# Layer 0 aggregation: self-loop folded into the diagonal adjacency block, z read straight from PSUM for most tiles, degree and residual arithmetic reworked

A Trainium2 kernel in raw Bass, reviewed for correctness before it was run.

## The reference

~~~python
import numpy as np
import jax
import jax.numpy as jnp
def _softmax(x, axis=-1):
    return jax.nn.softmax(x, axis=axis)
def _gelu(x):
    return jax.nn.gelu(x, approximate=True)
def _silu(x):
    return jax.nn.silu(x)
def _sigmoid(x):
    return jax.nn.sigmoid(x)
def _layernorm(x, axis=-1, eps=1e-05):
    m = jnp.mean(x, axis=axis, keepdims=True)
    v = jnp.var(x, axis=axis, keepdims=True)
    return (x - m) / jnp.sqrt(v + eps)
def _scatter_add(tgt, idx, src, axis=0):
    return tgt.at[idx].add(src)
def _segment_sum(src, seg, n):
    return jax.ops.segment_sum(src, seg, n)
kernel_name = 'mk_adj_resnorm_d2_adj_r2_045272'
def setup_inputs(seed: int=0):
    np.random.seed(seed)
    _w = jnp.asarray
    def _rec_inputs():
        import jax
        import jax.numpy as jnp
        _gk = jax.random.key(seed)
        x = 4.136e-05 + 0.9999 * jax.random.normal(jax.random.fold_in(_gk, 1), (4096, 256), jnp.float32)
        _w = (1.0 + jnp.arange(4096, dtype=jnp.float32)) ** (-0.5)
        _w = _w / _w.mean()
        _pij = jnp.clip(0.000488281 * _w[:, None] * _w[None, :], 0.0, 1.0)
        _a = jax.random.uniform(jax.random.fold_in(_gk, 2), (4096, 4096)) < _pij
        _a = jnp.logical_or(_a, jnp.swapaxes(_a, -1, -2))
        _af = _a.astype(jnp.float32)
        adj = _af
        return (x, adj)
    x, adj = _rec_inputs()
    def _L0_gnn_setup():
        import jax, jax.numpy as jnp
        import numpy as np
        N = 8192
        D_IN = 256
        D_OUT = 256
        AVG_DEG = 32.0
        key = jax.random.key(seed)
        k1, k2, k3, k4 = jax.random.split(key, 4)
        p = AVG_DEG / N
        adjacency = (jax.random.uniform(k1, (N, N)) < p).astype(jnp.float32)
        adjacency = jnp.maximum(adjacency, adjacency.T)
        node_degree = jnp.sum(adjacency, axis=1, keepdims=True) + 1.0
        x = jax.random.normal(k2, (N, D_IN), dtype=jnp.float32)
        W = jax.random.normal(k3, (D_IN, D_OUT), dtype=jnp.float32) * (1.0 / np.sqrt(D_IN))
        b = jax.random.normal(k4, (D_OUT,), dtype=jnp.float32) * 0.01
        return {'x': x, 'adjacency': adjacency, 'node_degree': node_degree, 'W': W, 'b': b}
    _L0_gnn_all = _L0_gnn_setup()
    _L0_gnn_in = {k: v for k, v in _L0_gnn_all.items() if k in ('W', 'b')}
    del _L0_gnn_all
    def _L1_gnn_setup():
        import jax, jax.numpy as jnp
        import numpy as np
        N = 3072
        D_IN = 256
        D_OUT = 256
        DENSITY = 0.005
        key = jax.random.key(seed)
        ks = jax.random.split(key, 12)
        x = jax.random.normal(ks[0], (N, D_IN), dtype=jnp.float32)
        adj_a = (jax.random.uniform(ks[1], (N, N)) < DENSITY).astype(jnp.float32)
        adj_b = (jax.random.uniform(ks[2], (N, N)) < DENSITY).astype(jnp.float32)
        W_sa = jax.random.normal(ks[3], (D_IN, D_OUT), dtype=jnp.float32) * (1.414 / np.sqrt(D_IN + D_OUT))
        a_sa = jax.random.normal(ks[4], (1, 2 * D_OUT), dtype=jnp.float32) * (1.414 / np.sqrt(1 + 2 * D_OUT))
        stdv = 1.0 / np.sqrt(D_OUT)
        W_gcnb = jax.random.uniform(ks[5], (D_IN, D_OUT), minval=-stdv, maxval=stdv, dtype=jnp.float32)
        b_gcnb = jax.random.uniform(ks[6], (D_OUT,), minval=-stdv, maxval=stdv, dtype=jnp.float32)
        s = 1.0 / np.sqrt(2 * D_IN)
        Wa = jax.random.uniform(ks[7], (1, 2 * D_IN), minval=-s, maxval=s, dtype=jnp.float32)
        ba = jax.random.uniform(ks[8], (1,), minval=-s, maxval=s, dtype=jnp.float32)
        Wb = jax.random.uniform(ks[9], (1, 2 * D_IN), minval=-s, maxval=s, dtype=jnp.float32)
        bb = jax.random.uniform(ks[10], (1,), minval=-s, maxval=s, dtype=jnp.float32)
        return {'x': x, 'adj_a': adj_a, 'adj_b': adj_b, 'W_sa': W_sa, 'a_sa': a_sa, 'W_gcnb': W_gcnb, 'b_gcnb': b_gcnb, 'Wa': Wa, 'ba': ba, 'Wb': Wb, 'bb': bb}
    _L1_gnn_all = _L1_gnn_setup()
    _L1_gnn_in = {k: v for k, v in _L1_gnn_all.items() if k in ('W_sa', 'a_sa', 'W_gcnb', 'b_gcnb', 'Wa', 'ba', 'Wb', 'bb')}
    del _L1_gnn_all
    return {'x': x, 'adj': adj, 'L0_gnn_W': _L0_gnn_in['W'], 'L0_gnn_b': _L0_gnn_in['b'], 'L1_gnn_W_sa': _L1_gnn_in['W_sa'], 'L1_gnn_a_sa': _L1_gnn_in['a_sa'], 'L1_gnn_W_gcnb': _L1_gnn_in['W_gcnb'], 'L1_gnn_b_gcnb': _L1_gnn_in['b_gcnb'], 'L1_gnn_Wa': _L1_gnn_in['Wa'], 'L1_gnn_ba': _L1_gnn_in['ba'], 'L1_gnn_Wb': _L1_gnn_in['Wb'], 'L1_gnn_bb': _L1_gnn_in['bb']}
def reference(x, adj, L0_gnn_W, L0_gnn_b, L1_gnn_W_sa, L1_gnn_a_sa, L1_gnn_W_gcnb, L1_gnn_b_gcnb, L1_gnn_Wa, L1_gnn_ba, L1_gnn_Wb, L1_gnn_bb):
    import jax
    import jax.numpy as jnp
    def _L0_gnn_ref(x, adjacency, node_degree, W, b):
        import jax, jax.numpy as jnp
        import numpy as np
        N = 8192
        D_IN = 256
        D_OUT = 256
        AVG_DEG = 32.0
        n = adjacency.shape[0]
        a_hat = adjacency + jnp.eye(n, dtype=adjacency.dtype)
        dinv = jax.lax.rsqrt(node_degree)
        a_norm = dinv * a_hat * dinv
        pooled = a_norm @ x + x
        return jax.nn.relu(pooled @ W + b)
    def _L1_gnn_ref(x, adj_a, adj_b, W_sa, a_sa, W_gcnb, b_gcnb, Wa, ba, Wb, bb):
        import jax, jax.numpy as jnp
        import numpy as np
        N = 3072
        D_IN = 256
        D_OUT = 256
        DENSITY = 0.005
        type_sum_a = adj_a @ x
        type_sum_b = adj_b @ x
        attn_a = jax.nn.sigmoid(jnp.concatenate([type_sum_a, x], axis=1) @ Wa.T + ba)
        attn_b = jax.nn.sigmoid(jnp.concatenate([type_sum_b, x], axis=1) @ Wb.T + bb)
        h = x @ W_sa
        Hd = h.shape[1]
        s_left = h @ a_sa[0, :Hd]
        s_right = h @ a_sa[0, Hd:]
        scores = s_left[:, None] + s_right[None, :]
        e = jnp.where(adj_a != 0, jnp.exp(-jax.nn.leaky_relu(scores, 0.01)), 0.0)
        attn = e / (jnp.sum(e, axis=1, keepdims=True) + 1e-05)
        x_a = attn @ h
        x_b = adj_b @ (x @ W_gcnb) + b_gcnb
        return jax.nn.sigmoid(attn_a * x_a + attn_b * x_b)
    deg = jnp.maximum((adj != 0).astype(jnp.float32).sum(-1), 1.0)
    x = _layernorm(x + _L0_gnn_ref(x, adj, deg[..., None], L0_gnn_W, L0_gnn_b), axis=-1)
    x = _layernorm(x + _L1_gnn_ref(x, adj, adj, L1_gnn_W_sa, L1_gnn_a_sa, L1_gnn_W_gcnb, L1_gnn_b_gcnb, L1_gnn_Wa, L1_gnn_ba, L1_gnn_Wb, L1_gnn_bb), axis=-1)
    return x
_drawn_inputs = setup_inputs
def setup_inputs(seed=0):
    import zlib
    import numpy as np
    out = dict(_drawn_inputs(seed))
    spreads = {}
    factors = {'L0_gnn_b': 8.0, 'L1_gnn_b_gcnb': 8.0}
    for name, (base, spread) in spreads.items():
        noise = np.random.default_rng([zlib.crc32(name.encode()), seed]).standard_normal(out[name].shape)
        drawn = base * np.exp(spread * noise) if base else spread * noise
        out[name] = jnp.asarray(drawn.astype(out[name].dtype))
    for name, factor in factors.items():
        out[name] = (out[name] * factor).astype(out[name].dtype)
    return out
~~~

## The kernel before

This version passed the check below.

Parts that the change does not touch are left out, as marked.

~~~python
from contextlib import ExitStack
import numpy as np
import concourse.bass as bass
from concourse import mybir
ALU = mybir.AluOpType
ACT = mybir.ActivationFunctionType
AX = mybir.AxisListType.X
F32, F16, F8 = mybir.dt.float32, mybir.dt.float16, mybir.dt.float8e4
U8 = mybir.dt.uint8
RMAX = bass.bass_isa.ReduceOp.max
RADD = bass.bass_isa.ReduceOp.add
P = 128
N = 4096
D = 256
T = N // P
KD = D // P
PW = 256
NPAN = N // PW
NQ = NPAN // 2
PT = 4
SJ = 2
GS = T // SJ
NSTRIP = NQ * GS
RING = 6
SLOTS = 3
ZACT = 10
ZLAG = 12
OUTER = 16
WTS = 12
WTS_AT = 8
WARM = 20
CH = 8
NCH = T // CH
YC = D + 1
GC = D + 2
HC = D + 1
NEX = 4
ROW = 272
WG = GC + NEX
WC = WG + D
EPS = 1e-5
F16_TOP = 32768.0
KAPPA = 16384.0
MU = 16384.0
X1S = 1024.0
PROJ = X1S * D ** 0.5
SLOPE = 0.01
EDGE, NONE = 8, 128
EDGE_VAL = 2.0 ** -6
XCUT = (0, 2, 4, 8, 16, 24, 32)
X1RING = 4
ER = 4
PER_PAIR = 4 * 5
BASE = 16512
O_X = 0
O_Z = O_X + T * 2 * ROW * 2
O_Y = O_Z + T * 2 * ROW * 2
O_C = O_Y + T * 2 * ROW * 2
O_S = O_C + SLOTS * 2 * T * PW
O_L1 = O_S + 4 * CH * PW * 4
O_PERS = O_L1 + 16384
TOP = 229344 - BASE
class Steps:
    def __init__(self, eng, sem):
        self.eng, self.sem, self.n, self.base = eng, sem, 0, 0
    def then(self, ins):
        ins.then_inc(self.sem, 1)
        self.n += 1
    def sync(self):
        self.eng.wait_ge(self.sem, self.n + self.base)
def build(nc, x, adj, W0, b0, Wsa, asa, Wg, bg, Wa, ba, Wb, bb, out):
    def at(name, shape, dt, off):
        size = int(np.prod(shape[1:])) * mybir.dt.size(dt)
        assert off + size <= TOP, (name, off + size, TOP)
# ... lines 75 to 79 left out
            t = at(name, shape, dt, self.off)
            self.off += -(-int(np.prod(shape[1:])) * mybir.dt.size(dt) // 32) * 32
            assert self.off <= self.end, (name, self.off, self.end)
            return t
    xs = at("xs", [P, T, ROW], F32, O_X)
    fa = at("fa", [P, T, 2, ROW], F16, O_X)
    zf = at("zf", [P, T, ROW], F32, O_Z)
    fb = at("fb", [P, T, 2, ROW], F16, O_Z)
    y = at("y", [P, T, 2, ROW], F16, O_Y)
    codes = at("codes", [P, SLOTS, 2, T, PW], U8, O_C)
    strip = at("strip", [P, RING, SJ, 2 * PW], F32, O_S)
    em = [at(f"em{m}", [P, 2, T, PW], F16, (O_C, O_Y)[m]) for m in range(2)]
    pan = at("pan", [P, 2, T, PW], U8, O_C + 2 * 2 * T * PW)
    ec = at("ec", [P, ER, CH, PW], F32, O_S)
    area = Area(O_S + RING * SJ * 2 * PW * 4, O_L1)
    x1 = area("x1", [P, X1RING, D], F32)
    x1t = area("x1t", [P, 2, 2, D], F16)
    zb = area("zb", [P, 2, D], F32)
    wabs = at("wabs", [P, KD, D], F32, O_S + RING * SJ * 2 * PW * 4)
    area = Area(O_L1, O_PERS)
    wsq = area("wsq", [P, KD, WC], F32)
    asab = area("asab", [P, 2 * D], F32)
    wsum = area("wsum", [P, WC], F32)
    wp = area("wp", [P, KD, WC], F32)
# ... lines 104 to 134 left out
    column = lambda n=1: (lambda a: slice(a[0], a[-1] + 1))([next(col) for _ in range(n)])
    XM, BAB = column(len(XCUT) - 1), column(2)
    XMX, XALL, XG, SX, K64 = (column() for _ in range(5))
    TMP, WMX, WN, AL, IAL, WS = (column() for _ in range(6))
    INVA, HINVA, EXS, QSC, QB = (column() for _ in range(5))
    NM, NMAX, WZ, MH, E8 = (column() for _ in range(5))
    BN, MV, VE, RS, SHIFT, DEG, REC = (
        slice(0, 6), slice(6, 8), slice(8, 9), slice(9, 10), slice(10, 11), slice(11, 12), slice(12, 13))
    ATT, TH, D2, RE2, CE = (slice(10, 12), slice(12, 14), slice(14, 15), slice(15, 16), slice(16, 17))
    a8d = nc.dram_tensor("a8_scratch", [NPAN, P, T, PW], U8)
    x1d = nc.dram_tensor("x1_scratch", [N, D], F32)
    sld = nc.dram_tensor("sl_scratch", [N], F32)
    sl0d = nc.dram_tensor("sl0_scratch", [2 * PW], F32)
    with ExitStack() as ctx:
        ps = ctx.enter_context(nc.psum_tensor("ps", [P, 8, 512], F32))
        block_sem = lambda name: ctx.enter_context(nc.semaphore(name))
        S = {}
        for name in (
            "wts_in", "w0_in", "wsq_ready", "wsum_ready", "wnorm_ready", "alpha_pow",
            "const_ready", "xmax_part", "xmax_all", "wabs_ready", "wz_all", "sx_ready", "cast_act", "cast_dve",
            "xt_done", "xt_ready", "z_done", "zf_act", "zf_dve", "yhi_ready", "ylo_ready", "acc_done", "zb_ready",
            "r_ready", "stat_ready", "rstd_ready",
            "shift_ready", "x1_ready", "x1t_done", "x1t_ready", "x1t_lo_ready", "wps_ready", "proj_done",
            "ghi_ready", "q_ready", "qa_ready", "hhi_ready", "hlo_ready", "glo_ready", "nsr_ready",
            "nsr_max", "nmax_ready", "arg_ready", "rr_ready", "sl_ready", "slt_done", "slrow_ready", "sl_out",
            "sl0_out", "ex_ready", "alpha_ready", "relu_ready", "exp_done", "ehigh_ready", "elow_ready",
            "asum_done", "esum_done", "gates_ready", "tanh_ready", "w_ready", "gated_ready", "attend_done",
# ... lines 162 to 169 left out
        XTP = lambda t: ps[:, 4 + t % 2, 0:D]
        ZP = lambda t: ps[:, 6 + t % 2, 0:D]
        ACC = lambda n: ps[:, n % PT, 0:YC]
        U = lambda n: ps[:, n % PT, 0:D]
        BG = lambda n: ps[:, 4 + n % 2, 0:WG]
        BH, BT = ps[:, 6, 0:D], ps[:, 7, 0:D]
        PA = lambda t: ps[:, t % 4, :]
        PH = lambda t: ps[:, 4 + t % 4, :]
        x_view = x.rearrange("(t p) d -> p t d", p=P)
        adj_view = adj.rearrange("(j p) c -> p j c", p=P)
        on_act = lambda s: s % 2 == 0
        def casts_until(s):
            mine = sum(on_act(i) for i in range(s + 1))
            return mine, s + 1 - mine
        def z_is_copied(eng, t):
            eng.wait_ge(*((S["zf_act"], t + 1) if t < ZACT else (S["zf_dve"], t + 1 - ZACT)))
        def gate(eng, sem, value, passed):
            eng.wait_ge(sem, value)
            eng.sem_inc(S[passed], 1)
        block = ctx.enter_context(nc.Block())
        @block.sync
        def _(sp):
            def load_weights():
                kp = lambda a, c: a.rearrange("o (s k p) -> s p (o k)", s=2, p=P)[c]
                sp.dma_start(wp[:, :, 0:D], Wg.rearrange("(k p) d -> p k d", p=P)).then_inc(S["wts_in"], 16)
                sp.dma_start(wp[:, :, WG:WC], Wsa.rearrange("(k p) d -> p k d", p=P)).then_inc(S["wts_in"], 16)
                with nc.allow_non_contiguous_dma(reason="256 weights, one column each"):
                    for c, (a, s) in enumerate(((Wa, 0), (Wb, 0), (Wa, 1), (Wb, 1))):
                        sp.dma_start(wp[:, :, D + c], kp(a, s)).then_inc(S["wts_in"], 16)
                sp.dma_start(asab[:], asa.rearrange("o d -> (o d)").partition_broadcast(P)).then_inc(S["wts_in"], 16)
                sp.dma_start(b0b[:], b0.partition_broadcast(P)).then_inc(S["wts_in"], 16)
                sp.dma_start(bgb[:], bg.partition_broadcast(P)).then_inc(S["wts_in"], 16)
                sp.dma_start(sc[:, BAB.start:BAB.start + 1], ba.partition_broadcast(P)).then_inc(S["wts_in"], 16)
                sp.dma_start(sc[:, BAB.start + 1:BAB.stop], bb.partition_broadcast(P)).then_inc(S["wts_in"], 16)
            def codes_when_cast(qq):
                for sem, n in zip(("cast_act", "cast_dve"), casts_until(qq * GS + GS - 1)):
                    sp.wait_ge(S[sem], n)
                for h in range(2):
                    sp.dma_start(a8d[2 * qq + h], codes[:, qq % SLOTS, h]).then_inc(codes_out[qq % SLOTS], 16)
            sp.dma_start(xs[:, 0:XCUT[1], 0:D], x_view[:, 0:XCUT[1], :]).then_inc(x_in[0], 16)
            sp.dma_start(w0[:], W0.rearrange("(k p) d -> p k d", p=P)).then_inc(S["w0_in"], 16)
# ... lines 211 to 213 left out
            for s in range(NSTRIP):
                if s >= RING:
                    sp.wait_ge(S["cast_act" if on_act(s - RING) else "cast_dve"],
                               casts_until(s - RING)[0 if on_act(s - RING) else 1])
                qq, g = s // GS, s % GS
# ... lines 219 to 224 left out
            last = (NQ - 3) % SLOTS
            sp.wait_ge(S["acc_done"], PT * (NQ - 2))
            for slot in (0, last):
                sp.wait_ge(codes_out[slot], 32 * len(range(slot, NQ - 2, SLOTS)))
            for m in range(2):
                sp.dma_start(pan[:, m], a8d[m]).then_inc(panel_in[m], 16)
            sp.wait_ge(S["ex_ready"], PT)
            with nc.allow_non_contiguous_dma(reason="512 values, once"):
                for m in range(2):
# ... lines 234 to 246 left out
            for c in range(SLOTS):
                sp.wait_ge(codes_out[c], 32 * len(range(c, NQ, SLOTS)))
            def sp_panel(s, k, m):
                gate(sp, S["relu_ready"], s * NCH + NCH, "passed_sp")
# ... lines 251 to 272 left out
        def _(pool):
            pool.memset(ident[:], 0.0).then_inc(S["pool_step"], 1)
            pool.wait_ge(S["pool_step"], 1)
            pool.affine_select(out=ident[:], in_=ident[:], compare_op=ALU.not_equal, fill=1.0, base=0,
                               pattern=[[-1, P]], channel_multiplier=1).then_inc(S["const_ready"], 1)
            pool.wait_ge(S["const_ready"], 2)
            pool.wait_ge(S["wabs_ready"], 1)
            pool.partition_all_reduce(wabs[:, 1, :], wabs[:, 0, :], P, RADD).then_inc(S["wz_all"], 1)
            pool.wait_ge(S["xmax_part"], 1)
            pool.partition_all_reduce(sc[:, XALL], sc[:, XMX], P, RMAX).then_inc(S["xmax_all"], 1)
            pool.wait_ge(S["wsq_ready"], 1)
            pool.partition_all_reduce(wsum[:], wsq[:, 1, :], P, RADD).then_inc(S["wsum_ready"], 1)
            pool.wait_ge(S["wnorm_ready"], 1)
            pool.tensor_tensor(sc[:, WN], sc[:, WMX], sc[:, MH], ALU.pow).then_inc(S["alpha_pow"], 1)
            pool.wait_ge(S["wts_in"], 16 * (WTS - 1))
            def z_with_bias(n):
                if n >= 2:
                    pool.wait_ge(S["r_ready"], n - 1)
                z_is_copied(pool, n)
                pool.tensor_tensor(zb[:, n % 2, :], zf[:, n, 0:D], b0b[:], ALU.add).then_inc(S["zb_ready"], 1)
            for n in range(2):
                z_with_bias(n)
            for n in range(T):
                ln = lnst[:, n % 2, :]
                pool.wait_ge(S["stat_ready"], n + 1)
                pool.tensor_tensor(ln[:, RS], ln[:, VE], sc[:, MH], ALU.pow).then_inc(S["rstd_ready"], 1)
                pool.wait_ge(S["rstd_ready"], n + 1)
                pool.tensor_scalar(ln[:, SHIFT], ln[:, RS], ln[:, 6:7], -1.0, ALU.mult, ALU.mult
                                   ).then_inc(S["shift_ready"], 1)
                if n + 2 < T:
                    z_with_bias(n + 2)
            pool.wait_ge(S["nsr_max"], 1)
            pool.partition_all_reduce(sc[:, NMAX], sc[:, NM], P, RMAX).then_inc(S["nmax_ready"], 1)
            def pool_rstd(t, e):
                gate(pool, S["ystat_ready"], t + 1, "passed_pool")
                pool.tensor_tensor(sc1[:, e, RS], sc1[:, e, VE], sc[:, MH], ALU.pow
                                   ).then_inc(S["yrstd_ready"], 1)
            with pool.Fori(0, T // 2) as k:
                for e in range(2):
                    pool_rstd(k * 2 + e, e)
        def cast_waits(eng, s):
            qq = s // GS
            eng.wait_ge(strip_in[s % RING], 16 * (s // RING + 1))
            if qq >= SLOTS:
                eng.wait_ge(S["acc_done"], PT * (qq - SLOTS + 1))
                eng.wait_ge(codes_out[qq % SLOTS], 32 * (qq // SLOTS))
        def codes_of(s):
            return codes[:, s // GS % SLOTS, :, s % GS * SJ:(s % GS + 1) * SJ, :].rearrange("p h j i -> p j h i")
        strip_of = lambda s: strip[:, s % RING].rearrange("p j (h i) -> p j h i", i=PW)
        def split_at(t):
            upto = lambda i: 0 if i < ZACT else min(i - 1, 2 * (i - ZACT) + 2)
            return range(upto(t - 1), T if t == T else upto(t))
        ACT_CASTS = [s for s in range(NSTRIP) if on_act(s)]
        DVE_CASTS = [s for s in range(NSTRIP) if not on_act(s)]
        @block.scalar
        def _(act):
            todo = iter(ACT_CASTS)
            def cast(count):
                for s in [next(todo) for _ in range(count)]:
                    cast_waits(act, s)
                    act.activation(codes_of(s), strip_of(s), ACT.Copy, scale=float(EDGE - NONE),
                                   bias=float(NONE)).then_inc(S["cast_act"], 1)
            def xt_copy(t):
                act.wait_ge(S["xt_done"], t + 1)
                if t >= 2:
                    act.wait_ge(S["z_done"], t - 1)
                act.copy(xt[:, t % 2, :], XTP(t)).then_inc(S["xt_ready"], 1)
            def z_copy(t):
                act.wait_ge(S["z_done"], t + 1)
                act.copy(zf[:, t, 0:D], ZP(t)).then_inc(S["zf_act"], 1)
            def y_hi(t):
                z_is_copied(act, t)
                if t == 0:
                    act.wait_ge(S["sx_ready"], 1)
                act.activation(y[:, t, 0, 0:D], zf[:, t, 0:D], ACT.Copy, scale=sc[:, SX]).then_inc(S["yhi_ready"], 1)
            for t in range(T):
                xt_copy(t)
                if 1 <= t <= ZACT:
                    z_copy(t - 1)
                for i in split_at(t):
                    y_hi(i)
                if 9 <= t < 25 and t % 2 == 1:
                    cast(1)
            for t in split_at(T):
                y_hi(t)
            def normalize(n):
                act.wait_ge(S["shift_ready"], n + 1)
                act.activation(x1[:, n % X1RING, :], x1[:, n % X1RING, :], ACT.Identity, scale=lnst[:, n % 2, RS],
                               bias=lnst[:, n % 2, SHIFT]).then_inc(S["x1_ready"], 1)
            def x1t_copy(n):
                t = n
                act.wait_ge(S["x1t_done"], n + 1)
                if n >= 2:
                    act.wait_ge(S["proj_done"], n - 1)
                act.activation(x1t[:, n % 2, 0, :], BT, ACT.Copy, scale=X1S).then_inc(S["x1t_ready"], 1)
                act.wait_ge(S["x1_ready"], n + 1)
                act.dma_start(x1d[t * P:(t + 1) * P, :], x1[:, n % X1RING, :]).then_inc(x1_out[n % X1RING], 16)
            def proj_copies(n):
# ... lines 371 to 374 left out
                act.activation(q[:, t:t + 1], BG(n)[:, GC + 3:WG], ACT.Exp, scale=sc[:, QSC], bias=sc[:, QB]
                               ).then_inc(S["q_ready"], 1)
                act.activation(ex[:, t, :], BG(n)[:, GC:WG], ACT.Copy, scale=sc[:, EXS]).then_inc(S["ex_ready"], 1)
                act.activation(fa[:, t, 0, 0:GC], BG(n)[:, 0:GC], ACT.Copy, scale=1.0 / PROJ
                               ).then_inc(S["ghi_ready"], 1)
                act.wait_ge(S["q_ready"], n + 1)
                act.activation(qa[:, t:t + 1], q[:, t:t + 1], ACT.Copy, scale=1.0 / PROJ).then_inc(S["qa_ready"], 1)
                act.wait_ge(S["qa_ready"], n + 1)
                act.activation(fb[:, t, 0, 0:D], BH, ACT.Copy, scale=qa[:, t:t + 1]).then_inc(S["hhi_ready"], 1)
            cast(4)
            normalize(0)
# ... lines 386 to 429 left out
            def gated(t, e):
                gate(act, S["gates_ready"], t + 1, "passed_act")
                gate(act, S["w_ready"], t + 1, "passed_act")
                act.activation(wb[:, e, :], w[:, e, :], ACT.Copy, scale=sc1[:, e, 11:12]).then_inc(S["gated_ready"], 1)
            def sigmoid(t, e):
                gate(act, S["attend_done"], t + 1, "passed_act")
                act.activation(sg[:, e, :], w[:, e, :], ACT.Tanh, scale=0.5).then_inc(S["sigmoid_ready"], 1)
            def act_panel(s, m):
                gates(s * 2, m, 0)
# ... lines 439 to 447 left out
                sigmoid(s * 2 + 1, 1)
            act.wait_ge(S["acc_done"], T)
            for c in range(SLOTS):
                act.wait_ge(codes_out[c], 32 * len(range(c, NQ, SLOTS)))
            for c in range(NCH):
                e_chunk(0, 0, c)
                if c == 0:
                    act.wait_ge(S["arg_ready"], 1)
                    act.activation(rr[:], tb[:], ACT.Exp, scale=-1.0).then_inc(S["rr_ready"], 1)
            for e in range(2):
                gates(e, 0, e)
# ... lines 459 to 472 left out
                sigmoid(T - 2 + e, e)
        @block.vector
        def _(dve):
            st = Steps(dve, S["dve_step"])
            todo = iter(DVE_CASTS)
            dve.memset(sc[:, MH], -0.5)
            dve.memset(y[:, :, 0, D:YC], 1.0)
            dve.memset(y[:, :, 1, D:YC], 0.0)
            dve.memset(sc[:, E8], EDGE * (1 - SLOPE)).then_inc(S["const_ready"], 1)
            def cast(count):
                for s in [next(todo) for _ in range(count)]:
                    cast_waits(dve, s)
                    dve.tensor_scalar(codes_of(s), strip_of(s), float(EDGE - NONE), float(NONE),
                                      ALU.mult, ALU.add).then_inc(S["cast_dve"], 1)
            def x_max(c):
                t0, t1 = XCUT[c], XCUT[c + 1]
                dve.wait_ge(x_in[c], 16)
                st.then(dve.tensor_reduce(sc[:, c:c + 1], xs[:, t0:t1, 0:D], mybir.AxisListType.XY, ALU.max,
                                          apply_absolute_value=True))
            def z_copy(t):
                dve.wait_ge(S["z_done"], t + 1)
                dve.tensor_copy(zf[:, t, 0:D], ZP(t)).then_inc(S["zf_dve"], 1)
            def z_bound():
                dve.wait_ge(S["w0_in"], 16)
                st.then(dve.scalar_tensor_tensor(out=wabs[:], in0=w0[:], scalar=-1.0, in1=w0[:], op0=ALU.mult,
                                                 op1=ALU.max))
                st.sync()
                dve.tensor_tensor(wabs[:, 0, :], wabs[:, 0, :], wabs[:, 1, :], ALU.add).then_inc(S["wabs_ready"], 1)
            def z_scale():
                dve.wait_ge(S["wz_all"], 1)
# ... lines 503 to 507 left out
                st.then(dve.tensor_scalar(sc[:, XG], sc[:, TMP], 1.0 / F16_TOP, None, ALU.mult))
                st.sync()
                st.then(dve.tensor_scalar(sc[:, K64], sc[:, XG], 1.0 / EDGE_VAL, None, ALU.mult))
                dve.reciprocal(sc[:, SX], sc[:, XG]).then_inc(S["sx_ready"], 1)
                dve.wait_ge(S["sx_ready"], 1)
            def y_lo(t):
                dve.wait_ge(S["yhi_ready"], t + 1)
                dve.scalar_tensor_tensor(out=y[:, t, 1, 0:D], in0=zf[:, t, 0:D], scalar=sc[:, SX],
                                         in1=y[:, t, 0, 0:D], op0=ALU.mult, op1=ALU.subtract
                                         ).then_inc(S["ylo_ready"], 1)
            def weight_column(k, c):
                dve.wait_ge(S["wts_in"], 16 * (WTS - 1))
                st.then(dve.scalar_tensor_tensor(out=wsum[:, 0:D], in0=wp[:, k, WG:WC], scalar=1.0,
                                                 in1=asab[:, c * D:(c + 1) * D], op0=ALU.mult, op1=ALU.mult,
                                                 accum_out=wp[:, k, GC + 2 + c:GC + 3 + c]))
                st.sync()
            def weight_squares():
                flat = lambda a: a.rearrange("p k c -> p (k c)")
                st.then(dve.tensor_tensor(flat(wsq[:]), flat(wp[:]), flat(wp[:]), ALU.mult))
                st.sync()
                dve.tensor_tensor(wsq[:, 1, :], wsq[:, 0, :], wsq[:, 1, :], ALU.add).then_inc(S["wsq_ready"], 1)
            def weight_norm():
                dve.wait_ge(S["wsum_ready"], 1)
                st.then(dve.tensor_reduce(sc[:, TMP], wsum[:], AX, ALU.max))
                st.sync()
                dve.tensor_scalar(sc[:, WMX], sc[:, TMP], 1e-30, None, ALU.max).then_inc(S["wnorm_ready"], 1)
            def weight_scale():
                dve.wait_ge(S["alpha_pow"], 1)
# ... lines 536 to 543 left out
                st.then(dve.tensor_scalar(sc[:, QB], sc[:, IAL], -SLOPE * F16_TOP, None, ALU.mult))
                dve.tensor_scalar(sc[:, INVA], sc[:, IAL], 1.0 / EDGE_VAL, None, ALU.mult).then_inc(S["alpha_ready"], 1)
            def weight_parts(part):
                st.sync()
                if part == 0:
                    st.then(dve.tensor_scalar(wps[:, :, 0, :], wp[:], sc[:, WS], None, ALU.mult))
                else:
                    dve.scalar_tensor_tensor(out=wps[:, :, 1, :], in0=wp[:], scalar=sc[:, WS], in1=wps[:, :, 0, :],
                                             op0=ALU.mult, op1=ALU.subtract).then_inc(S["wps_ready"], 1)
            z_bound()
            for c in range(len(XCUT) - 1):
                x_max(c)
            st.sync()
            dve.tensor_reduce(sc[:, XMX], sc[:, XM], AX, ALU.max).then_inc(S["xmax_part"], 1)
            z_scale()
            for t in range(ZACT, T):
                z_copy(t)
                for i in split_at(t):
                    y_lo(i)
                if 10 <= t < 26 and t % 2 == 0:
                    cast(1)
                if 18 <= t < 22:
                    weight_column((t - 18) // 2, t % 2)
                if t == 22:
                    weight_squares()
                if t == 26:
                    weight_norm()
                if t == 28:
                    weight_scale()
                if t in (29, 30):
                    weight_parts(t - 29)
            for t in split_at(T):
                y_lo(t)
            def g_lo(n):
                t = n
                dve.wait_ge(S["ghi_ready"], n + 1)
                dve.scalar_tensor_tensor(out=fa[:, t, 1, 0:GC], in0=BG(n)[:, 0:GC], scalar=1.0 / PROJ,
                                         in1=fa[:, t, 0, 0:GC], op0=ALU.mult, op1=ALU.subtract
                                         ).then_inc(S["glo_ready"], 1)
# ... lines 583 to 592 left out
                                         ).then_inc(S["x1t_lo_ready"], 1)
            def degree(n):
                ln = lnst[:, n % 2, :]
                dve.wait_ge(S["acc_done"], n + 1)
                if n >= 2:
                    dve.wait_ge(S["x1_ready"], n - 1)
                st.then(dve.tensor_scalar(ln[:, DEG], ps[:, n % PT, D:YC], 1.0 / EDGE_VAL, 1.0, ALU.mult, ALU.max))
                st.then(dve.scalar_tensor_tensor(out=U(n), in0=U(n), scalar=sc[:, K64], in1=zf[:, n, 0:D],
                                                 op0=ALU.mult, op1=ALU.add))
                st.sync()
                st.then(dve.reciprocal(ln[:, REC], ln[:, DEG]))
            def residual(n):
                ln = lnst[:, n % 2, :]
                st.sync()
                dve.wait_ge(S["zb_ready"], n + 1)
                dve.scalar_tensor_tensor(out=U(n), in0=U(n), scalar=ln[:, REC], in1=zb[:, n % 2, :], op0=ALU.mult,
                                         op1=ALU.add).then_inc(S["r_ready"], 1)
                if n >= X1RING:
                    dve.wait_ge(x1_out[n % X1RING], 16 * (n // X1RING))
                    dve.wait_ge(S["x1t_done"], n - X1RING + 1)
                dve.wait_ge(S["r_ready"], n + 1)
                st.then(dve.scalar_tensor_tensor(out=x1[:, n % X1RING, :], in0=U(n), scalar=0.0,
                                                 in1=xs[:, n, 0:D], op0=ALU.max, op1=ALU.add))
            def stats(n):
# ... lines 617 to 621 left out
                st.sync()
                dve.tensor_scalar(ln[:, VE], ln[:, 7:8], EPS, None, ALU.add).then_inc(S["stat_ready"], 1)
            def head(n):
                degree(n)
                residual(n)
                stats(n)
            def parts_lo(n):
                g_lo(n)
                h_lo(n)
            cast(2)
            head(0)
            cast(2)
            head(1)
            cast(2)
            x1t_lo(0)
            head(2)
            cast(2)
            head(3)
            parts_lo(0)
# ... lines 641 to 648 left out
            for n in range(PT + 2, T + 3):
# ... lines 650 to 652 left out
                if n == T + 2:
                    dve.wait_ge(S["ex_ready"], T)
                    dve.tensor_scalar(nsr[:], ex[:, :, 3], -1.0, None, ALU.mult).then_inc(S["nsr_ready"], 1)
                    dve.wait_ge(S["nsr_ready"], 1)
                    dve.tensor_reduce(sc[:, NM], nsr[:], AX, ALU.max).then_inc(S["nsr_max"], 1)
                    dve.tensor_copy(slc[:], ex[:, :, 2]).then_inc(S["sl_ready"], 1)
                g_lo(n - 3)
# ... lines 660 to 663 left out
                if n - 2 < T:
                    x1t_lo(n - 2)
                if n - 1 < T:
                    stats(n - 1)
                if more:
                    cast(2)
            assert next(todo, None) is None
            st.then(dve.tensor_scalar(sr8[:], ex[:, :, 3], float(EDGE), None, ALU.add))
            for m in range(2):
                dve.wait_ge(slb_in[m], 16)
            dve.wait_ge(S["nmax_ready"], 1)
            st.then(dve.tensor_scalar(slb[:], slb[:], sc[:, NMAX], None, ALU.min))
            for sem, n in zip(("cast_act", "cast_dve"), casts_until(NSTRIP - 1)):
                dve.wait_ge(S[sem], n)
            st.sync()
            def row_factors():
# ... lines 680 to 692 left out
                dve.scalar_tensor_tensor(out=fb[:, :, 1, D], in0=q[:], scalar=KAPPA, in1=fb[:, :, 0, D],
                                         op0=ALU.mult, op1=ALU.subtract).then_inc(S["hlo_ready"], 1)
                st.sync()
                dve.tensor_tensor(tb[:], tb[:], ta[:], ALU.add).then_inc(S["arg_ready"], 1)
            def denominators():
                dve.wait_ge(S["rr_ready"], 1)
                st.then(dve.tensor_scalar(rden[:], rr[:], 1.0 / (MU * KAPPA), None, ALU.mult))
                st.then(dve.tensor_scalar(rnum[:], rr[:], sc[:, IAL], 1.0 / MU, ALU.mult, ALU.mult))
                st.sync()
            def relu_chunk(s, slot, c, first=False):
                if not first:
                    gate(dve, S["elow_ready"], s * NCH + c + 1 - ER, "passed_dve")
# ... lines 705 to 714 left out
            def low_chunk(s, slot, c):
                gate(dve, S["ehigh_ready"], s * NCH + c + 1, "passed_dve")
                rows = slice(c * CH, (c + 1) * CH)
                dve.scalar_tensor_tensor(out=em[slot][:, 1, rows, :], in0=ec[:, c % ER], scalar=MU,
                                         in1=em[slot][:, 0, rows, :], op0=ALU.mult, op1=ALU.subtract
                                         ).then_inc(S["elow_ready"], 1)
            def panel_waits(slot, nth):
                gate(dve, panel_in[slot], nth * 16, "passed_dve")
                gate(dve, slb_in[slot], nth * 16, "passed_dve")
            def epi_w(t, m, e):
                gate(dve, S["gates_ready"], t + 1, "passed_dve")
                dve.scalar_tensor_tensor(out=w[:, e, :], in0=PA(m * 2 + e)[:, 0:D], scalar=sc[:, INVA], in1=bgb[:],
                                         op0=ALU.mult, op1=ALU.add).then_inc(S["w_ready"], 1)
            def epi_attend(t, m, e):
                s1 = sc1[:, e, :]
# ... lines 730 to 739 left out
                dve.scalar_tensor_tensor(out=w[:, e, :], in0=h[:, 0:D], scalar=s1[:, CE],
                                         in1=wb[:, e, :], op0=ALU.mult, op1=ALU.add).then_inc(S["attend_done"], 1)
            def epi_sum(t, e, nth):
                s1 = sc1[:, e, :]
                gate(dve, S["sigmoid_ready"], t + 1, "passed_dve")
# ... lines 745 to 753 left out
            def epi_norm(t, e, nth, first=False):
# ... lines 755 to 758 left out
                dve.tensor_scalar(ot[:, e, :], sg[:, e, :], s1[:, 6:7], s1[:, RS], ALU.subtract, ALU.mult
                                  ).then_inc(S["out_ready"], 1)
            def panel_step(s, m, nth, first=False):
                n = 1 - m
                a, b = s * 2, s * 2 + 1
                panel_waits(n, nth)
                relu_chunk(s + 1, n, 0)
                epi_norm(a - 1, 1, s, first)
# ... lines 767 to 815 left out
        def _(pe):
            pe.wait_ge(S["const_ready"], 2)
            for _ in range(WARM):
                pe.transpose(ps[:, 4, 0:P], ident[:], ident[:])
            def xt_step(t):
                c = max(i for i, t0 in enumerate(XCUT) if t0 <= t)
                pe.wait_ge(x_in[c], 16)
                if t >= 2:
                    pe.wait_ge(S["xt_ready"], t - 1)
                for k in range(KD):
                    mm = pe.transpose(XTP(t)[:, k * P:(k + 1) * P], xs[:, t, k * P:(k + 1) * P], ident[:])
                mm.then_inc(S["xt_done"], 1)
            def z_step(t):
                pe.wait_ge(S["xt_ready"], t + 1)
                if t == 0:
                    pe.wait_ge(S["w0_in"], 16)
                if t >= 2:
                    z_is_copied(pe, t - 2)
                for k in range(KD):
                    mm = pe.matmul(ZP(t), xt[:, t % 2, k * P:(k + 1) * P], w0[:, k, :], start=(k == 0),
                                   stop=(k == KD - 1))
                mm.then_inc(S["z_done"], 1)
            def rows_cast(qq, jb):
                strip_nr = qq * GS + jb // SJ
                mine = 0 if on_act(strip_nr) else 1
                pe.wait_ge(S[("cast_act", "cast_dve")[mine]], casts_until(strip_nr)[mine])
            def sum_rows(n, j0, j1):
                qq, h, e = n // PT, n % PT // 2, n % 2
                for jb in range(j0, j1):
                    if jb % SJ == 0 and n % PT == 0:
                        rows_cast(qq, jb)
                    for part in range(2):
                        mm = pe.matmul(ACC(n), codes[:, qq % SLOTS, h, jb, e * P:(e + 1) * P].bitcast(F8),
                                       y[:, jb, part, 0:YC], start=(jb == 0 and part == 0),
                                       stop=(jb == T - 1 and part == 1))
                if j1 == T:
                    mm.then_inc(S["acc_done"], 1)
            def pass0_rows(jb):
                pe.wait_ge(S["ylo_ready"], jb + 1)
                for n in range(PT):
                    sum_rows(n, jb, jb + 1)
            def t_step(n):
                pe.wait_ge(S["x1_ready"], n + 1)
                if n >= 1:
                    pe.wait_ge(S["x1t_lo_ready"], n)
                else:
                    z_is_copied(pe, T - 1)
                for k in range(KD):
                    mm = pe.transpose(BT[:, k * P:(k + 1) * P], x1[:, n % X1RING, k * P:(k + 1) * P], ident[:])
                mm.then_inc(S["x1t_done"], 1)
            def p_step(n):
                pe.wait_ge(S["x1t_lo_ready"], n + 1)
                if n == 0:
# ... lines 869 to 873 left out
                for b, c0, c1 in ((BG(n), 0, WG), (BH, WG, WC)):
                    for k in range(KD):
                        for x_part, w_part in ((0, 0), (0, 1), (1, 0)):
                            mm = pe.matmul(b, x1t[:, n % 2, x_part, k * P:(k + 1) * P],
                                           wps[:, k, w_part, c0:c1], start=(k == 0 and x_part + w_part == 0),
                                           stop=(k == KD - 1 and x_part == 1))
                mm.then_inc(S["proj_done"], 1)
            for t in range(T + 1):
                if t < T:
# ... lines 883 to 885 left out
                if 0 <= t - 1 - ZLAG < OUTER:
                    pass0_rows(t - 1 - ZLAG)
            pe.wait_ge(S["ylo_ready"], T)
            for n in range(PT):
                sum_rows(n, OUTER, T)
# ... lines 891 to 893 left out
            def sum_tile(n, between):
                pe.wait_ge(S["stat_ready"], n - PT + 1)
                for i in range(4):
                    sum_rows(n, i * T // 4, (i + 1) * T // 4)
# ... lines 898 to 931 left out
            pe.wait_ge(S["sl_ready"], 1)
            pe.transpose(ps[0:T, 7, 0:P], slc[:], ident[:]).then_inc(S["slt_done"], 1)
            pe.wait_ge(S["glo_ready"], T)
            a_rows(0, 0, 29, T).then_inc(S["asum_done"], 1)
# ... lines 936 to 978 left out
_INS = ['x', 'adj', 'L0_gnn_W', 'L0_gnn_b', 'L1_gnn_W_sa', 'L1_gnn_a_sa', 'L1_gnn_W_gcnb', 'L1_gnn_b_gcnb',
        'L1_gnn_Wa', 'L1_gnn_ba', 'L1_gnn_Wb', 'L1_gnn_bb']
def kernel(**inputs):
# ... lines 982 to 987 left out
    for name in _INS:
        a = _np.ascontiguousarray(inputs[name])
        arrays[f"in_{name}_dram"] = a
        args.append(nc.dram_tensor(f"in_{name}_dram", a.shape, _mybir.dt.from_np(a.dtype), kind="ExternalInput").ap())
    o = nc.dram_tensor("out_0_dram", (N, D), _mybir.dt.float32, kind="ExternalOutput").ap()
# ... lines 993 to 996 left out
~~~

## The change

The change takes the layer-0 self-loop off the vector and pool engines. The diagonal 128x128 block of each column tile is copied into an eight-deep ring `dg` with the identity added in fp8, so the PE accumulates (A+I)z and the count deg+1 directly. Only the first 14 z tiles are then kept in `zf`; later ones are split into high and low halves straight out of PSUM. The pool's `z_with_bias` and the vector engine's `z_copy` disappear, and the epilogue becomes one multiply by `RK` plus the bias.

~~~diff
--- before.py
+++ after.py
@@ -17,15 +17,17 @@
 PW = 256
 NPAN = N // PW
 NQ = NPAN // 2
 PT = 4
+DRING = 2 * PT
 SJ = 2
 GS = T // SJ
 NSTRIP = NQ * GS
 RING = 6
 SLOTS = 3
-ZACT = 10
-ZLAG = 12
+ZACT = 14
+SPLIT = 2
+ZLAG = 14
 OUTER = 16
 WTS = 12
 WTS_AT = 8
 WARM = 20
@@ -82,9 +84,9 @@
             assert self.off <= self.end, (name, self.off, self.end)
             return t
     xs = at("xs", [P, T, ROW], F32, O_X)
     fa = at("fa", [P, T, 2, ROW], F16, O_X)
-    zf = at("zf", [P, T, ROW], F32, O_Z)
+    zf = at("zf", [P, ZACT, D], F32, O_Z)
     fb = at("fb", [P, T, 2, ROW], F16, O_Z)
     y = at("y", [P, T, 2, ROW], F16, O_Y)
     codes = at("codes", [P, SLOTS, 2, T, PW], U8, O_C)
     strip = at("strip", [P, RING, SJ, 2 * PW], F32, O_S)
@@ -93,9 +95,10 @@
     ec = at("ec", [P, ER, CH, PW], F32, O_S)
     area = Area(O_S + RING * SJ * 2 * PW * 4, O_L1)
     x1 = area("x1", [P, X1RING, D], F32)
     x1t = area("x1t", [P, 2, 2, D], F16)
-    zb = area("zb", [P, 2, D], F32)
+    dg = area("dg", [P, DRING, P], U8)
+    eye = area("eye", [P, P], F32)
     wabs = at("wabs", [P, KD, D], F32, O_S + RING * SJ * 2 * PW * 4)
     area = Area(O_L1, O_PERS)
     wsq = area("wsq", [P, KD, WC], F32)
     asab = area("asab", [P, 2 * D], F32)
@@ -137,10 +140,10 @@
     XMX, XALL, XG, SX, K64 = (column() for _ in range(5))
     TMP, WMX, WN, AL, IAL, WS = (column() for _ in range(6))
     INVA, HINVA, EXS, QSC, QB = (column() for _ in range(5))
     NM, NMAX, WZ, MH, E8 = (column() for _ in range(5))
-    BN, MV, VE, RS, SHIFT, DEG, REC = (
-        slice(0, 6), slice(6, 8), slice(8, 9), slice(9, 10), slice(10, 11), slice(11, 12), slice(12, 13))
+    BN, MV, VE, RS, SHIFT, DEG, REC, RK = (
+        slice(0, 6), slice(6, 8), slice(8, 9), slice(9, 10), slice(10, 11), slice(11, 12), slice(12, 13), slice(13, 14))
     ATT, TH, D2, RE2, CE = (slice(10, 12), slice(12, 14), slice(14, 15), slice(15, 16), slice(16, 17))
     a8d = nc.dram_tensor("a8_scratch", [NPAN, P, T, PW], U8)
     x1d = nc.dram_tensor("x1_scratch", [N, D], F32)
     sld = nc.dram_tensor("sl_scratch", [N], F32)
@@ -151,9 +154,9 @@
         S = {}
         for name in (
             "wts_in", "w0_in", "wsq_ready", "wsum_ready", "wnorm_ready", "alpha_pow",
             "const_ready", "xmax_part", "xmax_all", "wabs_ready", "wz_all", "sx_ready", "cast_act", "cast_dve",
-            "xt_done", "xt_ready", "z_done", "zf_act", "zf_dve", "yhi_ready", "ylo_ready", "acc_done", "zb_ready",
+            "xt_done", "xt_ready", "z_done", "zf_act", "yhi_ready", "ylo_ready", "eye_ready", "diag_ready", "acc_done",
             "r_ready", "stat_ready", "rstd_ready",
             "shift_ready", "x1_ready", "x1t_done", "x1t_ready", "x1t_lo_ready", "wps_ready", "proj_done",
             "ghi_ready", "q_ready", "qa_ready", "hhi_ready", "hlo_ready", "glo_ready", "nsr_ready",
             "nsr_max", "nmax_ready", "arg_ready", "rr_ready", "sl_ready", "slt_done", "slrow_ready", "sl_out",
@@ -180,10 +183,10 @@
         on_act = lambda s: s % 2 == 0
         def casts_until(s):
             mine = sum(on_act(i) for i in range(s + 1))
             return mine, s + 1 - mine
-        def z_is_copied(eng, t):
-            eng.wait_ge(*((S["zf_act"], t + 1) if t < ZACT else (S["zf_dve"], t + 1 - ZACT)))
+        def z_is_taken(eng, t):
+            eng.wait_ge(*((S["zf_act"], t + 1) if t < ZACT else (S["ylo_ready"], nth_split[t])))
         def gate(eng, sem, value, passed):
             eng.wait_ge(sem, value)
             eng.sem_inc(S[passed], 1)
         block = ctx.enter_context(nc.Block())
@@ -283,25 +286,15 @@
             pool.wait_ge(S["wsq_ready"], 1)
             pool.partition_all_reduce(wsum[:], wsq[:, 1, :], P, RADD).then_inc(S["wsum_ready"], 1)
             pool.wait_ge(S["wnorm_ready"], 1)
             pool.tensor_tensor(sc[:, WN], sc[:, WMX], sc[:, MH], ALU.pow).then_inc(S["alpha_pow"], 1)
-            pool.wait_ge(S["wts_in"], 16 * (WTS - 1))
-            def z_with_bias(n):
-                if n >= 2:
-                    pool.wait_ge(S["r_ready"], n - 1)
-                z_is_copied(pool, n)
-                pool.tensor_tensor(zb[:, n % 2, :], zf[:, n, 0:D], b0b[:], ALU.add).then_inc(S["zb_ready"], 1)
-            for n in range(2):
-                z_with_bias(n)
             for n in range(T):
                 ln = lnst[:, n % 2, :]
                 pool.wait_ge(S["stat_ready"], n + 1)
                 pool.tensor_tensor(ln[:, RS], ln[:, VE], sc[:, MH], ALU.pow).then_inc(S["rstd_ready"], 1)
                 pool.wait_ge(S["rstd_ready"], n + 1)
                 pool.tensor_scalar(ln[:, SHIFT], ln[:, RS], ln[:, 6:7], -1.0, ALU.mult, ALU.mult
                                    ).then_inc(S["shift_ready"], 1)
-                if n + 2 < T:
-                    z_with_bias(n + 2)
             pool.wait_ge(S["nsr_max"], 1)
             pool.partition_all_reduce(sc[:, NMAX], sc[:, NM], P, RMAX).then_inc(S["nmax_ready"], 1)
             def pool_rstd(t, e):
                 gate(pool, S["ystat_ready"], t + 1, "passed_pool")
@@ -319,10 +312,12 @@
         def codes_of(s):
             return codes[:, s // GS % SLOTS, :, s % GS * SJ:(s % GS + 1) * SJ, :].rearrange("p h j i -> p j h i")
         strip_of = lambda s: strip[:, s % RING].rearrange("p j (h i) -> p j h i", i=PW)
         def split_at(t):
-            upto = lambda i: 0 if i < ZACT else min(i - 1, 2 * (i - ZACT) + 2)
-            return range(upto(t - 1), T if t == T else upto(t))
+            kept = range(min(ZACT, SPLIT * max(0, t - 1 - ZACT)), min(ZACT, SPLIT * max(0, t - ZACT)))
+            return [*kept, *([t - 1] if t > ZACT else [])]
+        SPLITS = [i for t in range(T + 1) for i in split_at(t)]
+        nth_split = {i: nth + 1 for nth, i in enumerate(SPLITS)}
         ACT_CASTS = [s for s in range(NSTRIP) if on_act(s)]
         DVE_CASTS = [s for s in range(NSTRIP) if not on_act(s)]
         @block.scalar
         def _(act):
@@ -340,22 +335,26 @@
             def z_copy(t):
                 act.wait_ge(S["z_done"], t + 1)
                 act.copy(zf[:, t, 0:D], ZP(t)).then_inc(S["zf_act"], 1)
             def y_hi(t):
-                z_is_copied(act, t)
                 if t == 0:
                     act.wait_ge(S["sx_ready"], 1)
-                act.activation(y[:, t, 0, 0:D], zf[:, t, 0:D], ACT.Copy, scale=sc[:, SX]).then_inc(S["yhi_ready"], 1)
+                if t < ZACT:
+                    act.wait_ge(S["zf_act"], t + 1)
+                else:
+                    act.wait_ge(S["z_done"], t + 1)
+                z = zf[:, t, :] if t < ZACT else ZP(t)
+                act.activation(y[:, t, 0, 0:D], z, ACT.Copy, scale=sc[:, SX]).then_inc(S["yhi_ready"], 1)
             for t in range(T):
                 xt_copy(t)
                 if 1 <= t <= ZACT:
                     z_copy(t - 1)
                 for i in split_at(t):
                     y_hi(i)
-                if 9 <= t < 25 and t % 2 == 1:
+                if 13 <= t < 29 and t % 2 == 1:
                     cast(1)
-            for t in split_at(T):
-                y_hi(t)
+            for i in split_at(T):
+                y_hi(i)
             def normalize(n):
                 act.wait_ge(S["shift_ready"], n + 1)
                 act.activation(x1[:, n % X1RING, :], x1[:, n % X1RING, :], ACT.Identity, scale=lnst[:, n % 2, RS],
                                bias=lnst[:, n % 2, SHIFT]).then_inc(S["x1_ready"], 1)
@@ -475,9 +474,9 @@
         def _(dve):
             st = Steps(dve, S["dve_step"])
             todo = iter(DVE_CASTS)
             dve.memset(sc[:, MH], -0.5)
-            dve.memset(y[:, :, 0, D:YC], 1.0)
+            dve.memset(y[:, :, 0, D:YC], 1.0 / EDGE_VAL)
             dve.memset(y[:, :, 1, D:YC], 0.0)
             dve.memset(sc[:, E8], EDGE * (1 - SLOPE)).then_inc(S["const_ready"], 1)
             def cast(count):
                 for s in [next(todo) for _ in range(count)]:
@@ -488,11 +487,8 @@
                 t0, t1 = XCUT[c], XCUT[c + 1]
                 dve.wait_ge(x_in[c], 16)
                 st.then(dve.tensor_reduce(sc[:, c:c + 1], xs[:, t0:t1, 0:D], mybir.AxisListType.XY, ALU.max,
                                           apply_absolute_value=True))
-            def z_copy(t):
-                dve.wait_ge(S["z_done"], t + 1)
-                dve.tensor_copy(zf[:, t, 0:D], ZP(t)).then_inc(S["zf_dve"], 1)
             def z_bound():
                 dve.wait_ge(S["w0_in"], 16)
                 st.then(dve.scalar_tensor_tensor(out=wabs[:], in0=w0[:], scalar=-1.0, in1=w0[:], op0=ALU.mult,
                                                  op1=ALU.max))
@@ -510,10 +506,11 @@
                 st.then(dve.tensor_scalar(sc[:, K64], sc[:, XG], 1.0 / EDGE_VAL, None, ALU.mult))
                 dve.reciprocal(sc[:, SX], sc[:, XG]).then_inc(S["sx_ready"], 1)
                 dve.wait_ge(S["sx_ready"], 1)
             def y_lo(t):
-                dve.wait_ge(S["yhi_ready"], t + 1)
-                dve.scalar_tensor_tensor(out=y[:, t, 1, 0:D], in0=zf[:, t, 0:D], scalar=sc[:, SX],
+                dve.wait_ge(S["yhi_ready"], nth_split[t])
+                z = zf[:, t, :] if t < ZACT else ZP(t)
+                dve.scalar_tensor_tensor(out=y[:, t, 1, 0:D], in0=z, scalar=sc[:, SX],
                                          in1=y[:, t, 0, 0:D], op0=ALU.mult, op1=ALU.subtract
                                          ).then_inc(S["ylo_ready"], 1)
             def weight_column(k, c):
                 dve.wait_ge(S["wts_in"], 16 * (WTS - 1))
@@ -549,20 +546,37 @@
                     st.then(dve.tensor_scalar(wps[:, :, 0, :], wp[:], sc[:, WS], None, ALU.mult))
                 else:
                     dve.scalar_tensor_tensor(out=wps[:, :, 1, :], in0=wp[:], scalar=sc[:, WS], in1=wps[:, :, 0, :],
                                              op0=ALU.mult, op1=ALU.subtract).then_inc(S["wps_ready"], 1)
+            def diagonal_value():
+                dve.wait_ge(S["const_ready"], 2)
+                dve.tensor_scalar(eye[:], ident[:], EDGE_VAL, None, ALU.mult).then_inc(S["eye_ready"], 1)
+            def diagonal(n):
+                qq, h, e = n // PT, n % PT // 2, n % 2
+                strip_nr = qq * GS + n // SJ
+                mine = 0 if on_act(strip_nr) else 1
+                dve.wait_ge(S[("cast_act", "cast_dve")[mine]], casts_until(strip_nr)[mine])
+                if n == 0:
+                    dve.wait_ge(S["eye_ready"], 1)
+                if n >= DRING:
+                    dve.wait_ge(S["acc_done"], n - DRING + 1)
+                dve.tensor_tensor(dg[:, n % DRING, :].bitcast(F8),
+                                  codes[:, qq % SLOTS, h, n, e * P:(e + 1) * P].bitcast(F8), eye[:], ALU.add, saturate=False
+                                  ).then_inc(S["diag_ready"], 1)
             z_bound()
             for c in range(len(XCUT) - 1):
                 x_max(c)
             st.sync()
             dve.tensor_reduce(sc[:, XMX], sc[:, XM], AX, ALU.max).then_inc(S["xmax_part"], 1)
             z_scale()
-            for t in range(ZACT, T):
-                z_copy(t)
+            diagonal_value()
+            for t in range(ZACT + 1, T):
                 for i in split_at(t):
                     y_lo(i)
-                if 10 <= t < 26 and t % 2 == 0:
+                if t % 2 == 0:
                     cast(1)
+                if t - ZACT - 1 < PT:
+                    diagonal(t - ZACT - 1)
                 if 18 <= t < 22:
                     weight_column((t - 18) // 2, t % 2)
                 if t == 22:
                     weight_squares()
@@ -571,10 +585,10 @@
                 if t == 28:
                     weight_scale()
                 if t in (29, 30):
                     weight_parts(t - 29)
-            for t in split_at(T):
-                y_lo(t)
+            for i in split_at(T):
+                y_lo(i)
             def g_lo(n):
                 t = n
                 dve.wait_ge(S["ghi_ready"], n + 1)
                 dve.scalar_tensor_tensor(out=fa[:, t, 1, 0:GC], in0=BG(n)[:, 0:GC], scalar=1.0 / PROJ,
@@ -595,18 +609,17 @@
                 ln = lnst[:, n % 2, :]
                 dve.wait_ge(S["acc_done"], n + 1)
                 if n >= 2:
                     dve.wait_ge(S["x1_ready"], n - 1)
-                st.then(dve.tensor_scalar(ln[:, DEG], ps[:, n % PT, D:YC], 1.0 / EDGE_VAL, 1.0, ALU.mult, ALU.max))
-                st.then(dve.scalar_tensor_tensor(out=U(n), in0=U(n), scalar=sc[:, K64], in1=zf[:, n, 0:D],
-                                                 op0=ALU.mult, op1=ALU.add))
+                st.then(dve.tensor_scalar(ln[:, DEG], ps[:, n % PT, D:YC], 2.0, 1.0, ALU.max, ALU.subtract))
                 st.sync()
                 st.then(dve.reciprocal(ln[:, REC], ln[:, DEG]))
+                st.sync()
+                st.then(dve.tensor_scalar(ln[:, RK], ln[:, REC], sc[:, K64], None, ALU.mult))
             def residual(n):
                 ln = lnst[:, n % 2, :]
                 st.sync()
-                dve.wait_ge(S["zb_ready"], n + 1)
-                dve.scalar_tensor_tensor(out=U(n), in0=U(n), scalar=ln[:, REC], in1=zb[:, n % 2, :], op0=ALU.mult,
+                dve.scalar_tensor_tensor(out=U(n), in0=U(n), scalar=ln[:, RK], in1=b0b[:], op0=ALU.mult,
                                          op1=ALU.add).then_inc(S["r_ready"], 1)
                 if n >= X1RING:
                     dve.wait_ge(x1_out[n % X1RING], 16 * (n // X1RING))
                     dve.wait_ge(S["x1t_done"], n - X1RING + 1)
@@ -627,11 +640,14 @@
                 stats(n)
             def parts_lo(n):
                 g_lo(n)
                 h_lo(n)
+            dve.wait_ge(S["wts_in"], 16 * (WTS - 1))
             cast(2)
             head(0)
             cast(2)
+            for i in range(PT):
+                diagonal(PT + i)
             head(1)
             cast(2)
             x1t_lo(0)
             head(2)
@@ -666,8 +682,11 @@
                 if n - 1 < T:
                     stats(n - 1)
                 if more:
                     cast(2)
+                    if (n - PT) % PT == PT - 1:
+                        for i in range(PT):
+                            diagonal(n + 1 + i)
             assert next(todo, None) is None
             st.then(dve.tensor_scalar(sr8[:], ex[:, :, 3], float(EDGE), None, ALU.add))
             for m in range(2):
                 dve.wait_ge(slb_in[m], 16)
@@ -829,9 +848,9 @@
                 pe.wait_ge(S["xt_ready"], t + 1)
                 if t == 0:
                     pe.wait_ge(S["w0_in"], 16)
                 if t >= 2:
-                    z_is_copied(pe, t - 2)
+                    z_is_taken(pe, t - 2)
                 for k in range(KD):
                     mm = pe.matmul(ZP(t), xt[:, t % 2, k * P:(k + 1) * P], w0[:, k, :], start=(k == 0),
                                    stop=(k == KD - 1))
                 mm.then_inc(S["z_done"], 1)
@@ -843,24 +862,26 @@
                 qq, h, e = n // PT, n % PT // 2, n % 2
                 for jb in range(j0, j1):
                     if jb % SJ == 0 and n % PT == 0:
                         rows_cast(qq, jb)
+                    a = codes[:, qq % SLOTS, h, jb, e * P:(e + 1) * P]
+                    if jb == n:
+                        pe.wait_ge(S["diag_ready"], n + 1)
+                        a = dg[:, n % DRING, :]
                     for part in range(2):
-                        mm = pe.matmul(ACC(n), codes[:, qq % SLOTS, h, jb, e * P:(e + 1) * P].bitcast(F8),
+                        mm = pe.matmul(ACC(n), a.bitcast(F8),
                                        y[:, jb, part, 0:YC], start=(jb == 0 and part == 0),
                                        stop=(jb == T - 1 and part == 1))
                 if j1 == T:
                     mm.then_inc(S["acc_done"], 1)
             def pass0_rows(jb):
-                pe.wait_ge(S["ylo_ready"], jb + 1)
+                pe.wait_ge(S["ylo_ready"], nth_split[jb])
                 for n in range(PT):
                     sum_rows(n, jb, jb + 1)
             def t_step(n):
                 pe.wait_ge(S["x1_ready"], n + 1)
                 if n >= 1:
                     pe.wait_ge(S["x1t_lo_ready"], n)
-                else:
-                    z_is_copied(pe, T - 1)
                 for k in range(KD):
                     mm = pe.transpose(BT[:, k * P:(k + 1) * P], x1[:, n % X1RING, k * P:(k + 1) * P], ident[:])
                 mm.then_inc(S["x1t_done"], 1)
             def p_step(n):
~~~

## The check

The check is the build for the chip, then a run in the instruction-level simulator with its race detector on. The run must end, and the outputs must be finite and agree with the reference within bounds. The ways it can end:

A. it passes
B. a data race: two accesses to the same memory (SBUF, PSUM or DRAM) that nothing orders, a PSUM bank conflict among them
C. a semaphore race: a wait that different increments can meet, or an increment or clear that is not ordered with a wait and can change what the wait sees
D. deadlock or hang: instructions wait on each other for ever, whether the build finds the cycle, the simulator stops, or the run times out
E. NaN or inf turns up in an output or on the way
F. wrong values: finite, but they differ from the reference by more than the check allows
G. a read of memory that was never written or still holds another tile's data, or an access out of bounds
H. the build refuses the kernel: no space, an operand or instruction that the hardware rules do not allow, or a check of the builder such as low-precision accumulation
I. the chip stops the program with an error

## The review, before the run

**Numerics of the epilogue (least trusted).** The reference computes `pooled = a_norm @ x + x`, and `dinv` is a column, so both factors scale rows. With z = xW, the value before the relu is (Az + z)/deg + z + b. It holds z twice: once divided by deg, and once whole.

- Before: `degree` made U·K64 + z. `residual` then multiplied by `REC` and added `zb`, where `zb` is `zf + b0b`. Both z terms were present.
- After: the PE accumulates 2^-6·SX·(A+I)z, because `eye` is `ident` times `EDGE_VAL`. `RK` is REC·K64, which undoes the scale and divides by deg. `residual` then adds only `in1=b0b[:]`. The result is (Az + z)/deg + b.
- The whole z is gone. The diagonal carries weight 1, not 1 + deg. `xs`, added after the relu, is the outer residual and cannot stand in for it. Beyond the first 14 tiles z is not kept in `zf` at all.
- z has a spread near 1, since W is scaled by 1/sqrt(256). The pre-relu error is therefore of order 1, and x1 and the output move by tenths or more. No sensible bound absorbs that.

**Diagonal block.** n = 4·qq + 2h + e is the column block, so row block n of `codes[..., h, n, e*P:...]` is the true diagonal. NONE is 0x80 = -0 and EDGE is 0x08 = 2^-6. The sums 0, 2^-6 and 2^-5 are exact in fp8. `a8d` still receives the raw codes, so layer 1 sees A without I.

**Degree.** The ones column is now 64, so the count is deg+1. max(·, 2) - 1 equals max(deg, 1), which is correct.

**`dg` ring.**
- Diagonals are issued as 0–3 in the first loop and 4–7 after `head(0)`. If the hidden `more` covers n ≤ 27, as the DVE cast total implies, 8–31 follow at n = 7, 11, …, 27. That gives 32 increments of `diag_ready`, in order.
- The PE waits `n + 1`. Reuse waits `acc_done` n-7, when the earlier reader is finished.
- A codes slot is recast only after `acc_done` of its group, which follows the diagonal reads through the PE.

**Split order.** SPLITS is 0, 1, 14, 2, 3, 15, …, 12, 13, 20, 21, …, 31, all 32 tiles once. ACT and DVE walk it identically, and the PE and DVE wait on `nth_split`.

**ZP banks 6 and 7.** `y_lo` waits for `y_hi`, so the two readers never share a bank at one time. `z_step(t)` waits on `ylo_ready` of t-2, or on `zf_act` for kept tiles. The wait removed from `t_step(0)` is covered by the PE's earlier wait for `ylo_ready` at T.

**Deadlock.** At PE t = 15, `z_step(14)` precedes `pass0_rows(0)`, so `y_hi(14)` and `y_lo(14)` can finish before `diagonal(0)`. Strip 0 is cast at ACT t = 13 and strip 1 at DVE t = 16; the PE needs them at 15 and 17. Both engines still cast eight strips in that loop. Diagonals 8–11 follow DVE step 7, which appears to need PE work only through tile 7. The hidden PE interleaving leaves some doubt, as does ACT's last cast, which `diagonal(28)` needs.

**Space and overlays.** The area holds 8192 bytes: 4096 for x1, 2048 for x1t, 1024 for `dg` and 512 for `eye` total 7680. Of these four, `wabs` overlaps only x1. `ec` overwrites `dg` and `eye` only after `degree(31)` has waited for all 32 `acc_done`. `fb` over `zf` is written after every split is finished.

**Same-engine order.** DEG, REC and RK each have a `st.sync()` between them, and `residual` syncs before it reads RK. `b0b` is covered by the new `wts_in` wait at 176, which equals the 11 DMAs.

**Builder.** `saturate=False`, the mixed fp8/fp32 operands, and column 13 of `lnst` (declared in hidden lines) cannot be closed from the text. None looks likely to be refused.

Chances: A 3%, B 2%, C 1%, D 4%, E 1%, F 82%, G 1%, H 5%, I 1%.
Forecast: F

## The result

The version gave wrong values.

~~~text
output 0 (4096, 256): relative error 4.594e-01 (under 2e-2 is asked for); farthest at (880, 130): 0.5937418937683105 for 4.182873249053955
~~~

## Why

**The term that was dropped.** The reference forms `a_norm = dinv * a_hat * dinv` with a column `dinv`, so row i of `a_hat` is divided by its own degree. It then takes `pooled = a_norm @ x + x`. With z = xW, the value before the relu is (Az + z)/deg + z + b. z appears twice: once inside the division and once at full weight.

The old code supplied both. `degree` computed U·`K64` + `zf[:, n, 0:D]`, and `residual` multiplied that by `REC` and added `zb`, which the pool had made as `zf` + `b0b`.

The new code supplies only the first. `diagonal_value` sets `eye` to `ident` times `EDGE_VAL`, so each row of a diagonal block gains one self-edge. The PE accumulates 2^-6·SX·(A+I)z. `RK` is `REC` times `K64`, which removes the scale and divides by the degree. `residual` then adds only the bias:

`scalar=ln[:, RK], in1=b0b[:]`

The result is (Az + z)/deg + b. The later `in1=xs[:, n, 0:D]` adds x outside the relu, as the reference also does, so it does not restore z.

**How the number arises.** z has a spread near 1, so the pre-relu error is of order 1. The setup gives row 880 an expected degree of about 4, so at about that degree its own z keeps a weight of about a quarter instead of one and a quarter. The tool reports 0.59 where 4.18 stands in the reference, the direction a lost positive z gives. A rough estimate for dropping the relu(z) part altogether is a relative error near 0.5. The reported 0.459 fits, since part of z survives in the quotient. Row 880 is in tile 6, which is still kept in `zf`, so the farthest element is not in one of the tiles split straight out of PSUM.

**Repair.** None is shown. z is still in SBUF as the halves `y`, scaled by `SX`, and `sc[:, XG]` is the inverse scale. A small change is one more operation in `residual`:

~~~python
st.then(dve.scalar_tensor_tensor(out=U(n), in0=U(n), scalar=ln[:, RK], in1=b0b[:],
                                 op0=ALU.mult, op1=ALU.add))
st.sync()
dve.scalar_tensor_tensor(out=U(n), in0=y[:, n, 0, 0:D], scalar=sc[:, XG], in1=U(n),
                         op0=ALU.mult, op1=ALU.add).then_inc(S["r_ready"], 1)
~~~

This is not run. It restores the missing term rather than silencing the check. The high half alone carries fp16 precision, far inside 2e-2; a second such operation with the low half would add the rest. `r_ready` still rises once per tile. `em[1]` later overlays `y`, and some lines around that overlay are not printed, so its order after the last `residual` should be confirmed. Restoring the full `zf` and adding it after the multiply by `RK` would also bring the term back, at the cost the change set out to save.

Changing the diagonal weight to 1 + deg is not a simple alternative. It needs the degree before the accumulation, and fp8 with three mantissa bits cannot hold every such integer.

**What has nothing to do with it.** The ones column of `1.0 / EDGE_VAL` and the max-then-subtract agree with max(deg, 1). The `dg` ring, the split order and the pool deletions as scheduling do not cause the loss of the term.

**What is not settled.** One run shows one combined error. It does not prove that the fp8 diagonal, the reordered splits or the new schedule are right on their own; a run with z restored would put them to the check.

## On a chip

Yes: the lost z is in the arithmetic the kernel asks for, so a chip that runs the kernel to its end would also return wrong activations. This rests on the code alone, since no page or chip run is needed for it.

## The review in hindsight

The review was right in both letter and cause. The deciding step was to write the reference as "(Az + z)/deg + z + b" and set the old and new epilogues against it, which showed that the new one yields "(Az + z)/deg + b". It also closed the tempting excuse that `xs` might stand in for the missing term.

Two things could be sharper. "The whole z is gone" is true of the sum, but z itself is still held, scaled, in `y`, and that is where a cheap repair lies. "Tenths or more" was a cautious size: the farthest element is off by about 3.6. Neither alters the forecast.

## What to carry to other kernels

When a term is folded into a matmul operand, expand the reference formula and count how often that term appears, and under which scale each time. Anything that goes into the accumulator is multiplied by every factor the epilogue applies, so a copy that must stay unscaled has to be added after that factor, or go in already multiplied by its inverse. When a change deletes a buffer or a helper, list every term it carried and point to the new line that carries each one.
